# A change to a kernel

A Trainium2 kernel in raw Bass. Each change is traced through the code before it is run; then its result is given, and at the end why.

## The inputs

From the reference program:

~~~python
kernel_name = 'mk_cond_resid_d4_seqx_r4_8ca259'
~~~

The reference program's inputs, by name, type and shape:

~~~text
x: float32 [64, 64, 512]
itok_B_0_3: int32 [64]
itok_B_0_6: int32 [64]
itok_B_0_7: int32 [64]
itok_B_1_198: int32 [64]
L0_cond_W_base: float32 [512, 512]
L0_cond_Wt: float32 [512, 512]
L0_cond_A: float32 [4, 16, 512]
L0_cond_B_w: float32 [4, 512, 16]
L0_cond_Wp: float32 [512, 512]
L0_cond_scaling: float32 [4]
L1_cond_W: float32 [512, 512]
L1_cond_A: float32 [8, 16, 512]
L1_cond_Bm: float32 [8, 512, 16]
L1_cond_scalings: float32 [8]
L2_cond_weights: float32 [8, 64, 64]
L3_cond_weights: float32 [200, 64, 64]
~~~

## The kernel

This version passes the check below. Parts that the changes do not touch are left out, as marked.

~~~python
from contextlib import ExitStack
import concourse.bass as bass
from concourse import mybir
ALU = mybir.AluOpType
ACT = mybir.ActivationFunctionType
F32 = mybir.dt.float32
F32R = mybir.dt.float32r
I32 = mybir.dt.int32
PART = 128
BATCH = 64
SEQ = 64
D = 512
RANK = 16
E0 = 4
E1 = 8
E2 = 8
E3 = 200
KC = D // PART
PAIRS = BATCH * SEQ // PART
QUAD = 4
# ... lines 21 to 27 stand in the diff
def wait(eng, sem, value):
    if not isinstance(value, int) or value > 0:
        eng.wait_ge(sem, value)
def build(nc, x, e0_ids, e1_ids, e2_ids, e3_ids, w_base, w_t, a0, b0, w_p, s0, w1, a1, b1, s1, w2, w3, out):
    ctx = ExitStack()
    with ctx:
        def sb(name, shape, dt=F32, of=ctx):
# ... lines 35 to 44 stand in the diff
        g_code = sb("g_code", [1, QUADS], I32)
        lane = sb("lane", [PART, PAIRS], I32)
        lane64 = sb("lane64", [PART, PAIRS], I32)
        w3_rows = sb("w3_rows", [PART, PAIRS], I32)
        first = ExitStack()
        w1_sb = sb("w1_sb", [PART, KC, D], of=first)
# ... lines 51 to 63 stand in the diff
        wt = sb("wt", [PART, 2, KC, D], F32R)
        wb = sb("wb", [PART, 2, KC, D], F32R)
        g1 = sb("g1", [PART, 2, KC, D], F32R)
        a0_sb = sb("a0_sb", [R0, D])
        a1_sb = sb("a1_sb", [PART, D])
        b0_sb = sb("b0_sb", [PART, E0, KC, RANK])
        b1_sb = sb("b1_sb", [PART, E1, KC, RANK])
        s0_sb = sb("s0_sb", [PART, E0])
        s1_sb = sb("s1_sb", [PART, E1])
        w2_sb = sb("w2_sb", [PART, E2 // 2, SEQ])
        b0_by = sb("b0_by", [PART, 2, KC, E0, RANK], F32R)
        b0_now = sb("b0_now", [PART, KC, E0, RANK])
        b1_by = sb("b1_by", [PART, KC, E1, RANK])
        a0T = sb("a0T", [PART, 2, KC, R0], F32R)
# ... lines 78 to 92 stand in the diff
        w2_sel = sb("w2_sel", [PART, QUAD, SEQ])
        w3_now = sb("w3_now", [PART, QUAD, SEQ])
# ... lines 95 to 116 stand in the diff
        b_scaled = sem("b_scaled")
        w3_plus = sem("w3_plus")
        setup_ps = sem("setup_ps")
        setup_act = sem("setup_act")
        setup_dve = sem("setup_dve")
        table_out = sem("table_out")
        iota_set, code_step, code_set, rows_set = sem("iota_set"), sem("code_step"), sem("code_set"), sem("rows_set")
        w2_placed = sem("w2_placed")
        p_done, p_set = sem("p_done"), sem("p_set")
        x_in = [sem(f"x_in{h}") for h in range(2)]
        y_done, yh_set, yl_set = sem("y_done"), sem("yh_set"), sem("yl_set")
        z_rest, z_rest2 = sem("z_rest"), sem("z_rest2")
        u_placed = sem("u_placed")
        z_done, zh_set, zl_set = sem("z_done"), sem("zh_set"), sem("zl_set")
        v_in = [sem(f"v_in{u}") for u in range(QUAD)]
        v_twice = sem("v_twice")
        o_done, o_set = sem("o_done"), sem("o_set")
        o_out = [sem(f"o_out{h}") for h in range(2)]
# ... lines 135 to 152 stand in the diff
        def bank_of(name):
            return bank[ORDER[name]]
# ... lines 155 to 175 stand in the diff
                sp.dma_start(x_raw[:, 2 * h:2 * h + 2, :],
                             x_rows[:, bass.ds(QUAD * i + 2 * h, 2), :]).then_inc(x_in[h], 16)
            def store_last(u):
                sp.wait_ge(o_set, QUAD * (QUADS - 1) + u + 1)
                sp.dma_start(out_rows[:, PAIRS - QUAD + u, :], o_sb[:, u, :]).then_inc(o_out[u // 2], 16)
            def store(i, h):
                sp.wait_ge(o_set, QUAD * i + 2 * h + 2)
                sp.dma_start(out_rows[:, bass.ds(QUAD * i + 2 * h, 2), :],
                             o_sb[:, 2 * h:2 * h + 2, :]).then_inc(o_out[h], 16)
            for h in range(2):
                load(0, h)
            def fetch_v(i, u):
# ... lines 188 to 207 stand in the diff
                fetch_v(0, u)
            def turn(i):
# ... lines 210 to 219 left out
            for h in range(2):
                sp.wait_ge(o_out[h], 16 * (QUADS - 1) + 32)
        @block.gpsimd
        def _(pool):
            nc.gpsimd.memset(ident[:, :], 0.0).then_inc(ones_set, 1)
            nc.gpsimd.iota(lane[:, :], pattern=[[0, PAIRS]], base=0, channel_multiplier=1).then_inc(iota_set, 1)
            nc.gpsimd.memset(owner[:, :], 1.0).then_inc(ones_set, 1)
            pool.wait_ge(ones_set, 2)
            nc.gpsimd.affine_select(out=ident[:, :], in_=ident[:, :], compare_op=ALU.not_equal, fill=1.0,
                                    base=0, pattern=[[-1, PART]], channel_multiplier=1).then_inc(ident_set, 1)
            nc.gpsimd.affine_select(out=owner[:, :], in_=owner[:, :], compare_op=ALU.is_ge, fill=0.0,
                                    base=0, pattern=[[-RANK, E1]], channel_multiplier=1).then_inc(ones_set, 1)
# ... lines 232 to 240 stand in the diff
                        out=w3_all[:, j, :], out_offset=None, in_=w3_flat,
                        in_offset=bass.IndirectOffsetOnAxis(ap=w3_rows[:, j:j + 1], axis=0)
                    ).then_inc(w3_in[min(j // QUAD, 2)], 16)
# ... lines 244 to 266 stand in the diff
                for u in range(QUAD):
# ... lines 268 to 275 left out
        def _(act):
            def read(name, dst, src):
                act.wait_ge(setup_ps, place[name] + 1)
                nc.scalar.activation(dst, src, ACT.Copy).then_inc(setup_act, 1)
            def read_table(name, first_e, heads, src):
                read(name, u_tab[:, 0, :, first_e:first_e + heads, :].rearrange("p k e r -> p k (e r)"),
# ... lines 282 to 322 stand in the diff
                wait(act, o_done, QUAD * i + u - 1)
                nc.scalar.activation(yy[u % 2][:, :, 0, :],
                                     y_ps[u % 2][:, :].rearrange("p (k t) -> p k t", k=KC),
                                     ACT.Copy).then_inc(yh_set, 1)
            def copy_p(i):
                act.wait_ge(p_done, 2 * QUAD * (i + 1))
                wait(act, y_done, QUAD * (i - 1))
                for b in range(2):
                    rows = slice(SEQ * b, SEQ * b + SEQ)
                    nc.scalar.activation(p_mix[rows, bass.ds(p_slot(i), QUAD), rows],
                                         p_ps[rows, 0:QUAD * SEQ].rearrange("p (n d) -> p n d", d=SEQ),
                                         ACT.Copy).then_inc(p_set, 1)
# ... lines 335 to 340 left out
            def copy_out(i, u):
                act.wait_ge(o_done, QUAD * i + u + 1)
                wait(act, o_out[u // 2], 16 * i)
                nc.scalar.activation(o_sb[:, u, :], o_ps[u % 2][:, :], ACT.Copy).then_inc(o_set, 1)
            def step(i, u, last):
                act.wait_ge(z_done, QUAD * i + u + 1)
                wait(act, o_done, QUAD * i + u - 1)
                for b in range(2):
                    rows, toks = slice(ZR // 2 * b, ZR // 2 * b + ZR // 2), slice(SEQ * b, SEQ * b + SEQ)
                    nc.scalar.activation(z[u % 2][rows, toks], z_ps[rows, toks], ACT.Copy).then_inc(zh_set, 1)
                if u == 2 and not last:
                    copy_p(i + 1)
                if not (last and u == QUAD - 1):
                    high_y(i, u + 1)
# ... lines 355 to 365 stand in the diff
                step(0, u, False)
# ... lines 367 to 372 left out
        def _(dve):
# ... lines 374 to 380 left out
            for b in range(2):
                half = slice(SEQ * b, SEQ * b + SEQ)
                link(nc.vector.tensor_scalar(lane64[half, :], lane[half, :], float(-SEQ * b), None, ALU.add))
                last = nc.vector.scalar_tensor_tensor(
# ... lines 385 to 389 left out
            def scale(n, b_in, b_sb, b_by, s_sb):
                dve.wait_ge(b_in, 32)
                nc.vector.tensor_tensor(b_by[:, :, :, :].rearrange("p s e r -> p e s r"), b_sb[:, :, :, :],
                                        s_sb[:, :].unsqueeze(2).unsqueeze(3).to_broadcast([PART, n, KC, RANK]),
                                        ALU.mult).then_inc(b_scaled, 1)
            def read(name, dst, src, in1, op):
                dve.wait_ge(setup_ps, place[name] + 1)
                nc.vector.tensor_tensor(dst, src, in1, op).then_inc(setup_dve, 1)
            def low(dst, src, high, ready):
                dve.wait_ge(setup_act, ACT_DONE[ready])
                nc.vector.tensor_tensor(dst, src, high.bitcast(F32), ALU.subtract).then_inc(setup_dve, 1)
            def read_low(name, dst, src, high):
                dve.wait_ge(setup_act, ACT_DONE[name])
                read(name, dst, src, high.bitcast(F32), ALU.subtract)
# ... lines 404 to 441 stand in the diff
            ef = code_part[:, 0, :].rearrange("p (j b) -> p b j", b=2)
            link(nc.vector.scalar_tensor_tensor(out=ef_code[:, :], in0=ef[:, 1], scalar=float(E0 * E1),
                                                in1=ef[:, 0], op0=ALU.mult, op1=ALU.add))
            src, step_of = ids[0:1, 2, :], float(E2)
            for to in (code_part[:, 1, 0:BATCH // 2], code_part[:, 2, 0:BATCH // 4], g_code[:, :]):
                two = src.rearrange("p (j b) -> p b j", b=2)
                last = nc.vector.scalar_tensor_tensor(out=to, in0=two[:, 1], scalar=step_of, in1=two[:, 0],
                                                      op0=ALU.mult, op1=ALU.add)
                src, step_of = to, step_of * step_of
# ... lines 451 to 466 stand in the diff
                wait(dve, o_done, QUAD * i + u - 1)
                nc.vector.tensor_tensor(yy[u % 2][:, :, 1, :], y_ps[u % 2][:, :].rearrange("p (k t) -> p k t", k=KC),
                                        yy[u % 2][:, :, 0, :].bitcast(F32), ALU.subtract).then_inc(yl_set, 1)
            def low_z(i, u):
                half = ZR // 2
                for b in range(2):
                    rows, toks = slice(half * b, half * b + half), slice(SEQ * b, SEQ * b + SEQ)
                    nc.vector.tensor_tensor(z_part[ZR + half * b:ZR + half * (b + 1), 0, toks], z_ps[rows, toks],
                                            z[u % 2][rows, toks].bitcast(F32), ALU.subtract).then_inc(z_rest, 1)
# ... lines 476 to 506 left out
            def turn(i, last=False):
                for u in range(QUAD):
                    dve.wait_ge(zh_set, 2 * (QUAD * i + u + 1))
                    low_z(i, u)
                    if not (last and u == QUAD - 1):
                        low_y(i, u + 1)
                    if u == 0 and not last:
                        add_w3(i + 1)
# ... lines 515 to 531 stand in the diff
                turn(i)
            turn(QUADS - 1, last=True)
        @block.tensor
        def _(pe):
            def free_bank(name):
                last = None
                for before in list(ORDER)[:place[name]]:
                    if ORDER[before] == ORDER[name]:
                        last = before
                if last in ACT_DONE:
                    pe.wait_ge(setup_act, ACT_DONE[last])
                if last in DVE_DONE:
                    pe.wait_ge(setup_dve, DVE_DONE[last])
            def mm(dst, lhsT, rhs, start, stop):
                return nc.tensor.matmul(dst, lhsT, rhs, start=start, stop=stop)
            def product(dst, lhsT, rhs, chunks=KC):
                for k in range(chunks):
                    for a, b in ((0, 0), (0, 1), (1, 0)):
                        last = mm(dst, lhsT(a, k), rhs(b, k), k == 0 and a == b == 0, k == chunks - 1 and a == 1)
                return last
            def flip(name, src, chunks, rows=PART):
                for k in range(chunks):
# ... lines 554 to 598 stand in the diff
                last = nc.tensor.transpose(bank_of("w2T")[0:SEQ, PART * n:PART * n + PART],
                                           w2_sb[:, n, :], ident[:, :])
            last.then_inc(setup_ps, 1)
# ... lines 602 to 638 stand in the diff
                wait(pe, p_set, 2 * i)
            def token_mix(i):
                for u in range(QUAD):
                    for b in range(2):
                        rows = slice(SEQ * b, SEQ * b + SEQ)
                        mm(p_ps[rows, SEQ * u:SEQ * u + SEQ], w2_sel[rows, u, :], w3_now[rows, u, :],
                           True, True).then_inc(p_done, 1)
            def mix(i, u):
# ... lines 647 to 651 left out
                for k in range(KC):
                    cols = slice(PART * k, PART * k + PART)
                    last = mm(y_ps[u % 2][:, cols], x_raw[:, u, cols],
                              p_mix[:, bass.ds(p_slot(i) + u, 1), :].rearrange("p a d -> p (a d)"), True, True)
                last.then_inc(y_done, 1)
            def step(i, u, last):
# ... lines 658 to 672 left out
                for k in range(KC):
                    mm(o_ps[n][:, :], yy[n][:, k, 0, :], g01[:, 0, k, :], k == 0, False)
                    mm(o_ps[n][:, :], yy[n][:, k, 0, :], g01[:, 1, k, :], False, False)
                    mm(o_ps[n][:, :], yy[n][:, k, 1, :], g01[:, 0, k, :], False, False)
                pe.wait_ge(zl_set, 2 * (QUAD * i + u + 1))
# ... lines 678 to 688 stand in the diff
                step(0, u, False)
# ... lines 690 to 712 left out
~~~

## The check

Each version is built for the chip and then run in the instruction-level simulator with its race detector on. The run must end, and the outputs must be finite and agree with the reference within bounds. A version can fail by a data race, a semaphore race, a deadlock, NaN or inf, wrong values, a read of memory that it has not written, or a refusal by the build. The simulator fills memory that was never written with NaN and refuses most reads of bytes that still belong to an earlier tile.

## Change 1, to the kernel above

~~~diff
--- before.py
+++ after.py
@@ -21,7 +21,7 @@
 QUADS = PAIRS // QUAD
 R0 = E0 * RANK
 R1 = E1 * RANK
-T0_ROWS = E1 * R0
+EF = E0 * E1
 ZR = 4 * RANK
 def p_slot(i):
     return QUAD * (i & 1)
@@ -35,10 +35,12 @@
             return of.enter_context(nc.sbuf_tensor(name, shape, dt))
         def sem(name):
             return ctx.enter_context(nc.semaphore(name))
-        v_table = nc.dram_tensor("v_table", [T0_ROWS + R1, 2 * D], F32, kind="Internal").ap()
+        v_table = nc.dram_tensor("v_table", [R0 + R1, 2 * D], F32, kind="Internal").ap()
         ident = sb("ident", [PART, PART])
         ident2 = sb("ident2", [PART, SEQ])
+        fold = sb("fold", [PART, R0], F32R)
         owner = sb("owner", [PART, E1])
+        owner0 = sb("owner0", [PART, E0])
         ids = sb("ids", [PART, 4, BATCH], I32)
         code_part = sb("code_part", [1, 3, BATCH], I32)
         ef_code = sb("ef_code", [1, PAIRS], I32)
@@ -51,13 +53,14 @@
         wp_sb = sb("wp_sb", [PART, KC, D], of=first)
         first.close()
         g01 = sb("g01", [PART, 2, KC, D], F32R)
-        wb_sb = sb("wb_sb", [PART, KC, D])
-        wt_sb = sb("wt_sb", [PART, KC, D])
+        second = ExitStack()
+        wb_sb = sb("wb_sb", [PART, KC, D], of=second)
+        wt_sb = sb("wt_sb", [PART, KC, D], of=second)
+        second.close()
         u_sel = [sb(f"u_sel{n}", [PART, KC, 2, ZR], F32R) for n in range(2)]
+        v_sel = [sb(f"v_sel{u}", [PART, 2, D], F32R) for u in range(QUAD)]
         third = ExitStack()
         wpT = sb("wpT", [PART, 2, KC, D], F32R, of=third)
-        third.close()
-        t0_parts = sb("t0_parts", [PART, E1 // 2, 2, D], F32R, of=third)
         third.close()
         o_sb = sb("o_sb", [PART, QUAD, D])
         yy = [sb(f"yy{n}", [PART, KC, 2, PART], F32R) for n in range(2)]
@@ -78,15 +81,16 @@
         a1T = sb("a1T", [PART, 2, KC, R1], F32R)
         v0 = sb("v0", [R0, D])
         v0T = sb("v0T", [PART, 2, KC, 2, R0], F32R)
-        u0T = sb("u0T", [R0, D])
+        u0T = sb("u0T", [PART, D], F32R)
         gu1T = sb("gu1T", [PART, D])
+        gu1 = sb("gu1", [PART, KC, E1, RANK])
         v1 = sb("v1", [PART, D])
         v1_parts = sb("v1_parts", [PART, 2, D], F32R)
-        cross_all = sb("cross_all", [PART, E1, R0])
-        cross = sb("cross", [PART, 2, E1, R0], F32R)
-        v0g1 = sb("v0g1", [PART, D])
-        t0_sum = sb("t0_sum", [PART, 2, D])
-        u_tab = sb("u_tab", [PART, 2, KC, E0 + E1, RANK], F32R)
+        cross_all = sb("cross_all", [PART, E1, E0, RANK])
+        cross = sb("cross", [PART, 2, EF * RANK], F32R)
+        v0g1_parts = sb("v0g1_parts", [R0, 2, D], F32R)
+        up_sum = sb("up_sum", [PART, 2, EF * RANK])
+        u_tab = sb("u_tab", [PART, 2, KC, E0 + EF, RANK], F32R)
         w2T = sb("w2T", [PART, E2, SEQ])
         w3_all = sb("w3_all", [PART, PAIRS, SEQ])
         p_mix = sb("p_mix", [PART, 2 * QUAD, PART])
@@ -95,22 +99,24 @@
         x_raw = sb("x_raw", [PART, QUAD, D])
         z = [sb(f"z{n}", [PART, PART], F32R) for n in range(2)]
         z_part = sb("z_part", [PART, 2, PART])
-        v_sel = [sb(f"v_sel{u}", [PART, 2, D], F32R) for u in range(QUAD)]
         y_ps = [ctx.enter_context(nc.psum_tensor(f"y_ps{n}", [PART, D], F32)) for n in range(2)]
-        spare_ps = [ctx.enter_context(nc.psum_tensor(f"spare_ps{n}", [PART, D], F32)) for n in range(2)]
         o_ps = [ctx.enter_context(nc.psum_tensor(f"o_ps{n}", [PART, D], F32)) for n in range(2)]
         z_ps = ctx.enter_context(nc.psum_tensor("z_ps", [PART, D], F32))
         p_ps = ctx.enter_context(nc.psum_tensor("p_ps", [PART, D], F32))
-        bank = [y_ps[0][:, :], spare_ps[0][:, :], y_ps[1][:, :], spare_ps[1][:, :],
-                o_ps[0][:, :], o_ps[1][:, :], z_ps[:, :], p_ps[:, :]]
+        spare_ps = [ctx.enter_context(nc.psum_tensor(f"spare_ps{n}", [PART, D], F32)) for n in range(2)]
+        bank = [y_ps[0][:, :], p_ps[:, :], y_ps[1][:, :], spare_ps[0][:, :],
+                o_ps[0][:, :], o_ps[1][:, :], z_ps[:, :], spare_ps[1][:, :]]
         ones_set = sem("ones_set")
         ident_set = sem("ident_set")
         ident2_set = sem("ident2_set")
         zero_set = sem("zero_set")
         ids_in, e3_in = sem("ids_in"), sem("e3_in")
-        a1_in, w1_in, wb_in = sem("a1_in"), sem("w1_in"), sem("wb_in")
+        a1_in = sem("a1_in")
+        w1_in = [sem(f"w1_in{k}") for k in range(KC)]
+        wb_in = [sem(f"wb_in{k}") for k in range(KC)]
         a0_in, wt_in = sem("a0_in"), sem("wt_in")
-        wp_in = [sem(f"wp_in{h}") for h in range(2)]
+        wp_in = sem("wp_in")
+        wt_split = sem("wt_split")
         b0_in, b1_in, w2_in = sem("b0_in"), sem("b1_in"), sem("w2_in")
         w3_in = [sem(f"w3_in{n}") for n in range(3)]
         w1_plus, wb_plus = sem("w1_plus"), sem("wb_plus")
@@ -135,18 +141,19 @@
         x_rows = x.rearrange("(n b) s d -> n (b s) d", b=2).rearrange("n p d -> p n d")
         out_rows = out.rearrange("(n b) s d -> n (b s) d", b=2).rearrange("n p d -> p n d")
         w3_flat = w3.rearrange("e c d -> (e c) d")
-        ORDER = {"wpT_0": 0, "wpT_1": 1, "wpT_2": 2, "wpT_3": 3, "v0": 4, "a1T": 1, "g1_0": 5, "v0T": 2,
-                 "g1_1": 6, "g1_2": 7, "g1_3": 0, "cross": 3, "w2T": 2, "a0T": 4, "v1": 0, "v0g1": 6, "gu1T": 7,
-                 "g01_0": 1, "t0_0": 2, "t0_1": 3, "t0_2": 4, "t0_3": 5, "gu1": 6, "u0T": 7,
-                 "g01_1": 0, "u0": 1, "g01_2": 2, "g01_3": 3}
-        ACT_STEPS = ["wpT_0", "b0_high", "wpT_1", "wpT_2", "wpT_3", "v0", "a1T", "g1_0", "v0T", "g1_1",
-                     "g1_2", "g1_3", "wb_high_0", "wb_high_1", "a0T", "cross_high", "v1", "v1_high",
-                     "wt_high", "v0g1", "gu1T", "g01_0", "t0_0_high", "t0_1_high", "t0_2_high", "t0_3_high",
-                     "gu1", "u0T", "g01_1", "u0", "g01_2", "g01_3"]
-        DVE_STEPS = ["wpT_0", "wpT_1", "wpT_2", "wpT_3", "b0_low", "a1T", "v0T", "g1_0", "g1_1",
-                     "g1_2", "g1_3", "wb_low_0", "wb_low_1", "cross", "cross_low", "w2T_0", "w2T", "v1_low", "a0T",
-                     "wt_low", "g01_0", "t0_0", "t0_1", "t0_0_low", "t0_2", "t0_1_low", "t0_3", "t0_2_low",
-                     "t0_3_low", "gu1", "g01_1", "u0", "g01_2", "g01_3"]
+        ORDER = {"g1_0": 0, "a1T": 1, "g1_1": 2, "wpT_0": 3, "wpT_1": 0, "wpT_2": 1, "wpT_3": 2,
+                 "v0": 3, "g1_2": 0, "g1_3": 1, "w2T": 2, "a0T": 3, "v0T": 0, "v1": 2, "gu1T": 1, "cross": 3,
+                 "v0g1": 2, "u0T": 0, "gu1": 3, "u0": 1, "up_0": 0, "up_1": 2, "up_2": 3, "up_3": 1,
+                 "g01_0": 6, "g01_1": 4, "g01_2": 5, "g01_3": 7}
+        ACT_STEPS = ["g1_0", "wb_high_0", "a1T", "g1_1", "wb_high_1", "b0_high",
+                     "wpT_0", "wpT_1", "wpT_2", "wpT_3", "wb_high_2", "wb_high_3", "wt_high", "v0", "g1_2", "g1_3",
+                     "a0T", "v0T", "v1", "v1_high", "gu1T", "cross_high", "v0g1", "u0T", "gu1", "u0",
+                     "up_0", "up_1", "up_2", "up_3", "g01_0", "g01_1", "g01_2", "g01_3"]
+        DVE_STEPS = ["g1_0", "wb_low_0", "a1T", "g1_1", "wb_low_1", "b0_low",
+                     "wpT_0", "wpT_1", "wpT_2", "wpT_3", "wb_low_2", "wb_low_3", "g1_2", "g1_3", "w2T_0", "w2T",
+                     "a0T", "v0T", "v1_low", "cross", "cross_low", "v0g1", "u0T", "u0",
+                     "up_sum_0", "up_sum_1", "up_0", "up_sum_2", "up_1", "up_sum_3", "up_2", "up_3",
+                     "g01_0", "g01_1", "g01_2", "g01_3"]
         ACT_DONE = {name: n + 1 for n, name in enumerate(ACT_STEPS)}
         DVE_DONE = {name: n + 1 for n, name in enumerate(DVE_STEPS)}
         place = {name: n for n, name in enumerate(ORDER)}
@@ -155,21 +162,20 @@
         block = ctx.enter_context(nc.Block())
         @block.sync
         def _(sp):
-            wp_rows = w_p.rearrange("(c p) d -> p c d", p=PART)
-            sp.dma_start(wp_sb[:, 0:2, :], wp_rows[:, 0:2, :]).then_inc(wp_in[0], 16)
-            sp.dma_start(ids[:, 3, :], e3_ids.partition_broadcast(PART)).then_inc(e3_in, 16)
-            sp.dma_start(wp_sb[:, 2:4, :], wp_rows[:, 2:4, :]).then_inc(wp_in[1], 16)
-            sp.dma_start(b0_sb[:, :, :, :], b0.rearrange("e (p s) r -> p e s r", s=KC)).then_inc(b0_in, 16)
-            sp.dma_start(s0_sb[:, :], s0.partition_broadcast(PART)).then_inc(b0_in, 16)
-            sp.dma_start(w1_sb[:, :, :], w1.rearrange("(c p) d -> p c d", p=PART)).then_inc(w1_in, 16)
-            for n, t in enumerate((e0_ids, e1_ids, e2_ids)):
-                sp.dma_start(ids[:, n, :], t.partition_broadcast(PART)).then_inc(ids_in, 16)
-            sp.dma_start(a1_sb[:, :], a1.rearrange("f r d -> (f r) d")).then_inc(a1_in, 16)
-            sp.dma_start(wb_sb[:, :, :], w_base.rearrange("(c p) d -> p c d", p=PART)).then_inc(wb_in, 16)
-            sp.dma_start(b1_sb[:, :, :, :], b1.rearrange("e (p s) r -> p e s r", s=KC)).then_inc(b1_in, 16)
-            sp.dma_start(s1_sb[:, :], s1.partition_broadcast(PART)).then_inc(b1_in, 16)
-            sp.dma_start(a0_sb[:, :], a0.rearrange("e r d -> (e r) d")).then_inc(a0_in, 16)
-            sp.dma_start(w2_sb[:, :, :], w2.rearrange("(n g) c d -> (g c) n d", g=2)).then_inc(w2_in, 16)
+            w1_rows = w1.rearrange("(c p) d -> p c d", p=PART)
+            wb_rows = w_base.rearrange("(c p) d -> p c d", p=PART)
+            def load_w1(k):
+                cols = slice(PART * k, PART * k + PART)
+                sp.dma_start(w1_sb[:, :, cols], w1_rows[:, :, cols]).then_inc(w1_in[k], 16)
+            def load_wb(k):
+                sp.dma_start(wb_sb[:, k, :], wb_rows[:, k, :]).then_inc(wb_in[k], 16)
+            for k in range(2):
+                load_w1(k)
+                load_wb(k)
+            sp.dma_start(wp_sb[:, :, :], w_p.rearrange("(c p) d -> p c d", p=PART)).then_inc(wp_in, 16)
+            for k in range(2, KC):
+                load_w1(k)
+                load_wb(k)
             sp.dma_start(wt_sb[:, :, :], w_t.rearrange("(c p) d -> p c d", p=PART)).then_inc(wt_in, 16)
             def load(i, h):
                 wait(sp, y_done, QUAD * (i - 1) + 2 * h + 2)
@@ -188,20 +194,19 @@
                 wait(sp, o_done, QUAD * (i - 1) + u + 1)
                 code = sp.value_load(ef_code[0:1, bass.ds(QUAD * i + u, 1)], min_val=0, max_val=(E0 * E1) ** 2 - 1)
                 for b in range(2):
-                    ef = (code >> (5 * b)) & (E0 * E1 - 1)
+                    e = (code >> (5 * b)) & (E0 - 1)
                     f = (code >> (5 * b + 2)) & (E1 - 1)
-                    for part, row in ((0, ef * RANK), (1, f * RANK + T0_ROWS)):
+                    for part, row in ((0, e * RANK), (1, f * RANK + R0)):
                         to = 32 * b + 16 * part
                         sp.dma_start(v_sel[u][to:to + RANK, :, :].rearrange("p h d -> p (h d)").bitcast(F32),
                                      v_table[bass.ds(row, RANK), :]).then_inc(v_in[u], 16)
             sp.wait_ge(setup_dve, DVE_DONE["v1_low"])
-            sp.dma_start(v_table[T0_ROWS:, :],
+            sp.dma_start(v_table[R0:, :],
                          v1_parts[:, :, :].rearrange("p h d -> p (h d)").bitcast(F32)).then_inc(table_out, 16)
-            for n in range(E1 // 2):
-                sp.wait_ge(setup_dve, DVE_DONE[f"t0_{n}_low"])
-                sp.dma_start(v_table[PART * n:PART * n + PART, :],
-                             t0_parts[:, n, :, :].rearrange("p h d -> p (h d)").bitcast(F32)).then_inc(table_out, 16)
-            sp.wait_ge(table_out, 16 * (1 + E1 // 2))
+            sp.wait_ge(setup_dve, DVE_DONE["v0g1"])
+            sp.dma_start(v_table[0:R0, :],
+                         v0g1_parts[:, :, :].rearrange("p h d -> p (h d)").bitcast(F32)).then_inc(table_out, 16)
+            sp.wait_ge(table_out, 32)
             sp.wait_ge(zero_set, 3 + QUAD)
             sp.wait_ge(code_set, 1)
             for u in range(QUAD):
@@ -232,9 +237,6 @@
             pool.wait_ge(ones_set, 3)
             nc.gpsimd.affine_select(out=owner[:, :], in_=owner[:, :], compare_op=ALU.is_ge, fill=0.0,
                                     base=RANK - 1, pattern=[[RANK, E1]], channel_multiplier=-1).then_inc(ident_set, 1)
-            for t in z:
-                nc.gpsimd.memset(t[:, :].bitcast(F32), 0.0).then_inc(zero_set, 1)
-            nc.gpsimd.memset(p_mix[:, :, :], 0.0).then_inc(zero_set, 1)
             def gather_w3(pairs):
                 for j in pairs:
                     pool.indirect_dma_start(
@@ -244,23 +246,38 @@
             def place_u(i, u):
                 code = pool.value_load(ef_code[0:1, bass.ds(QUAD * i + u, 1)], min_val=0, max_val=(E0 * E1) ** 2 - 1)
                 for b in range(2):
-                    for part, e in ((0, (code >> (5 * b)) & (E0 - 1)), (1, ((code >> (5 * b + 2)) & (E1 - 1)) + E0)):
+                    for part, e in ((0, (code >> (5 * b)) & (E0 - 1)), (1, ((code >> (5 * b)) & (EF - 1)) + E0)):
                         col = 32 * b + 16 * part
                         nc.gpsimd.tensor_copy(
                             u_sel[u % 2][:, :, :, col:col + RANK],
                             u_tab[:, :, :, bass.ds(e, 1), :].rearrange("p h k a r -> p k h (a r)")
                         ).then_inc(u_placed, 1)
+            def add_identity(k):
+                pool.wait_ge(w1_in[k], 16)
+                blk = w1_sb[:, k, PART * k:PART * k + PART]
+                nc.gpsimd.tensor_tensor(blk, blk, ident[:, :], ALU.add).then_inc(w1_plus, 1)
+                pool.wait_ge(wb_in[k], 16)
+                blk = wb_sb[:, k, PART * k:PART * k + PART]
+                nc.gpsimd.tensor_tensor(blk, blk, ident[:, :], ALU.add).then_inc(wb_plus, 1)
+            for k in range(2):
+                add_identity(k)
+            for t in z:
+                nc.gpsimd.memset(t[:, :].bitcast(F32), 0.0).then_inc(zero_set, 1)
+            nc.gpsimd.memset(p_mix[:, :, :], 0.0).then_inc(zero_set, 1)
+            for k in range(2, KC):
+                add_identity(k)
             pool.wait_ge(rows_set, 1)
             gather_w3(range(0, QUAD))
-            pool.wait_ge(wb_in, 16)
-            for k in range(KC):
-                blk = wb_sb[:, k, PART * k:PART * k + PART]
-                nc.gpsimd.tensor_tensor(blk, blk, ident[:, :], ALU.add).then_inc(wb_plus, 1)
+            pool.wait_ge(setup_act, ACT_DONE["wt_high"])
+            nc.gpsimd.tensor_tensor(wt[:, 1, :, :], wt_sb[:, :, :], wt[:, 0, :, :].bitcast(F32),
+                                    ALU.subtract).then_inc(wt_split, 1)
+            gather_w3(range(QUAD, 2 * QUAD))
+            pool.wait_ge(wt_split, 1)
+            pool.wait_ge(setup_dve, DVE_DONE["wb_low_3"])
             for t in v_sel:
                 nc.gpsimd.memset(t[:, 1, :].bitcast(F32), 0.0).then_inc(zero_set, 1)
-            gather_w3(range(QUAD, 2 * QUAD))
             pool.wait_ge(code_set, 1)
-            pool.wait_ge(setup_dve, DVE_DONE["u0"])
+            pool.wait_ge(setup_dve, DVE_DONE["up_3"])
             for u in range(2):
                 place_u(0, u)
             for i in range(QUADS):
@@ -282,41 +299,51 @@
                      src.rearrange("p (k r) -> p k r", k=KC))
             def high(dst, src):
                 nc.scalar.activation(dst, src, ACT.Copy).then_inc(setup_act, 1)
+            sc = nc.scalar
+            sc.dma_start(ids[:, 3, :], e3_ids.partition_broadcast(PART)).then_inc(e3_in, 16)
+            sc.dma_start(a1_sb[:, :], a1.rearrange("f r d -> (f r) d")).then_inc(a1_in, 16)
+            sc.dma_start(b0_sb[:, :, :, :], b0.rearrange("e (p s) r -> p e s r", s=KC)).then_inc(b0_in, 16)
+            sc.dma_start(s0_sb[:, :], s0.partition_broadcast(PART)).then_inc(b0_in, 16)
+            for n, t in enumerate((e0_ids, e1_ids, e2_ids)):
+                sc.dma_start(ids[:, n, :], t.partition_broadcast(PART)).then_inc(ids_in, 16)
+            sc.dma_start(w2_sb[:, :, :], w2.rearrange("(n g) c d -> (g c) n d", g=2)).then_inc(w2_in, 16)
+            sc.dma_start(a0_sb[:, :], a0.rearrange("e r d -> (e r) d")).then_inc(a0_in, 16)
+            sc.dma_start(b1_sb[:, :, :, :], b1.rearrange("e (p s) r -> p e s r", s=KC)).then_inc(b1_in, 16)
+            sc.dma_start(s1_sb[:, :], s1.partition_broadcast(PART)).then_inc(b1_in, 16)
+            def high_wb(k):
+                act.wait_ge(wb_plus, k + 1)
+                high(wb[:, 0, k, :], wb_sb[:, k, :])
+            def read_g1(k):
+                read(f"g1_{k}", g1[:, 0, k, :], bank_of(f"g1_{k}"))
+            read_g1(0)
+            high_wb(0)
+            read("a1T", a1T[:, 0, :, :].rearrange("p k r -> p (k r)"), bank_of("a1T"))
+            read_g1(1)
+            high_wb(1)
+            act.wait_ge(b_scaled, 1)
+            high(b0_by[:, 0, :, :, :], b0_now[:, :, :, :])
             for s in range(KC):
                 read(f"wpT_{s}", wpT[:, 0, s, :], bank_of(f"wpT_{s}"))
-                if s == 0:
-                    act.wait_ge(b_scaled, 1)
-                    high(b0_by[:, 0, :, :, :], b0_now[:, :, :, :])
+            high_wb(2)
+            high_wb(3)
+            act.wait_ge(wt_in, 16)
+            high(wt[:, 0, :, :], wt_sb[:, :, :])
             read("v0", v0[:, :], bank_of("v0")[0:R0, :])
-            read("a1T", a1T[:, 0, :, :].rearrange("p k r -> p (k r)"), bank_of("a1T"))
-            for k in range(KC):
-                read(f"g1_{k}", g1[:, 0, k, :], bank_of(f"g1_{k}"))
-                if k == 0:
-                    read("v0T", v0T[:, 0, :, :, :], bank_of("v0T")[:, 0:KC * R0].rearrange("p (k r) -> p k r", k=KC)
-                         .unsqueeze(2).to_broadcast([PART, KC, 2, R0]))
-            act.wait_ge(wb_plus, KC)
-            for h in range(2):
-                high(wb[:, 0, 2 * h:2 * h + 2, :], wb_sb[:, 2 * h:2 * h + 2, :])
+            read_g1(2)
+            read_g1(3)
             read("a0T", a0T[:, 0, :, :].rearrange("p k r -> p (k r)"), bank_of("a0T")[:, 0:KC * R0])
-            act.wait_ge(setup_dve, DVE_DONE["cross"])
-            high(cross[:, 0, :, :], cross_all[:, :, :])
+            read("v0T", v0T[:, 0, :, :, :], bank_of("v0T")[:, 0:KC * R0].rearrange("p (k r) -> p k r", k=KC)
+                 .unsqueeze(2).to_broadcast([PART, KC, 2, R0]))
             read("v1", v1[:, :].rearrange("p (n s) -> p s n", s=KC),
                  bank_of("v1").rearrange("p (s n) -> p s n", s=KC))
             act.wait_ge(setup_act, ACT_DONE["v1"])
             high(v1_parts[:, 0, :], v1[:, :])
-            act.wait_ge(wt_in, 16)
-            high(wt[:, 0, :, :], wt_sb[:, :, :])
-            read("v0g1", v0g1[:, :], bank_of("v0g1"))
             read("gu1T", gu1T[:, :], bank_of("gu1T"))
-            read("g01_0", g01[:, 0, 0, :], bank_of("g01_0"))
-            for n in range(E1 // 2):
-                act.wait_ge(setup_dve, DVE_DONE[f"t0_{n}"])
-                high(t0_parts[:, n, 0, :], t0_sum[:, n % 2, :])
-            read_table("gu1", E0, E1, bank_of("gu1"))
-            read("u0T", u0T[:, :], bank_of("u0T")[0:R0, :])
-            read("g01_1", g01[:, 0, 1, :], bank_of("g01_1"))
-            read_table("u0", 0, E0, bank_of("u0")[:, 0:KC * R0])
-            read("g01_2", g01[:, 0, 2, :], bank_of("g01_2"))
+            act.wait_ge(setup_dve, DVE_DONE["cross"])
+            high(cross[:, 0, :], cross_all[:, :, :, :].rearrange("p f e r -> p (f e r)"))
+            read("v0g1", v0g1_parts[:, 0, :], bank_of("v0g1")[0:R0, :])
+            read("u0T", u0T[0:R0, :], bank_of("u0T")[0:R0, :])
+            read("gu1", gu1[:, :, :, :].rearrange("p k f r -> p (k f r)"), bank_of("gu1"))
             def high_y(i, u):
                 i, u = i + u // QUAD, u % QUAD
                 act.wait_ge(y_done, QUAD * i + u + 1)
@@ -355,11 +382,15 @@
                 if not (last and u == QUAD - 1):
                     double_v(i, u + 1)
                 copy_out(i, u)
+            act.wait_ge(zero_set, 3)
+            copy_p(0)
+            read_table("u0", 0, E0, bank_of("u0")[:, 0:KC * R0])
+            for k in range(KC):
+                act.wait_ge(setup_dve, DVE_DONE[f"up_sum_{k}"])
+                high(u_tab[:, 0, k, E0:, :].rearrange("p e r -> p (e r)"), up_sum[:, k % 2, :])
+            for t in range(KC):
+                read(f"g01_{t}", g01[:, 0, t, :], bank_of(f"g01_{t}"))
             act.wait_ge(zero_set, 3 + QUAD)
-            act.wait_ge(setup_dve, DVE_DONE["wt_low"])
-            copy_p(0)
-            read("g01_3", g01[:, 0, 3, :], bank_of("g01_3"))
-            act.wait_ge(table_out, 16 * (1 + E1 // 2))
             high_y(0, 0)
             double_v(0, 0)
             for u in range(QUAD):
@@ -404,38 +435,39 @@
             def read_low_table(name, first_e, heads, src):
                 now = u_tab[:, :, :, first_e:first_e + heads, :].rearrange("p h k e r -> p h k (e r)")
                 read_low(name, now[:, 1], src.rearrange("p (k r) -> p k r", k=KC), now[:, 0])
+            def low_wb(k):
+                low(wb[:, 1, k, :], wb_sb[:, k, :], wb[:, 0, k, :], f"wb_high_{k}")
+            def low_g1(k):
+                read_low(f"g1_{k}", g1[:, 1, k, :], bank_of(f"g1_{k}"), g1[:, 0, k, :])
             scale(E0, b0_in, b0_sb, b0_now, s0_sb)
+            low_g1(0)
+            low_wb(0)
+            read_low("a1T", a1T[:, 1, :, :].rearrange("p k r -> p (k r)"), bank_of("a1T"),
+                     a1T[:, 0, :, :].rearrange("p k r -> p (k r)"))
+            low_g1(1)
+            low_wb(1)
+            low(b0_by[:, 1, :, :, :], b0_now[:, :, :, :], b0_by[:, 0, :, :, :], "b0_high")
             for s in range(KC):
                 read_low(f"wpT_{s}", wpT[:, 1, s, :], bank_of(f"wpT_{s}"), wpT[:, 0, s, :])
-            low(b0_by[:, 1, :, :, :], b0_now[:, :, :, :], b0_by[:, 0, :, :, :], "b0_high")
             dve.wait_ge(ident_set, 2)
-            dve.wait_ge(w1_in, 16)
-            for k in range(KC):
-                blk = w1_sb[:, k, PART * k:PART * k + PART]
-                nc.vector.tensor_tensor(blk, blk, ident[:, :], ALU.add).then_inc(w1_plus, 1)
             for b in range(2):
                 half = slice(SEQ * b, SEQ * b + SEQ)
                 nc.vector.tensor_copy(ident2[half, :], ident[half, half]).then_inc(ident2_set, 1)
-            read_low("a1T", a1T[:, 1, :, :].rearrange("p k r -> p (k r)"), bank_of("a1T"),
-                     a1T[:, 0, :, :].rearrange("p k r -> p (k r)"))
-            read_low("v0T", v0T[:, 1, :, :, :], bank_of("v0T")[:, 0:KC * R0].rearrange("p (k r) -> p k r", k=KC)
-                     .unsqueeze(2).to_broadcast([PART, KC, 2, R0]), v0T[:, 0, :, :, :])
-            for k in range(KC):
-                read_low(f"g1_{k}", g1[:, 1, k, :], bank_of(f"g1_{k}"), g1[:, 0, k, :])
+                nc.vector.tensor_copy(fold[half, :], ident[half, half]).then_inc(ident2_set, 1)
+            nc.vector.tensor_tensor(owner0[:, :], owner[:, 0:E0], owner[:, E0:], ALU.add).then_inc(ident2_set, 1)
+            low_wb(2)
+            low_wb(3)
             scale(E1, b1_in, b1_sb, b1_by, s1_sb)
-            for h in range(2):
-                low(wb[:, 1, 2 * h:2 * h + 2, :], wb_sb[:, 2 * h:2 * h + 2, :], wb[:, 0, 2 * h:2 * h + 2, :],
-                    f"wb_high_{h}")
-            read("cross", cross_all[:, :, :], bank_of("cross")[:, 0:R0].unsqueeze(1).to_broadcast([PART, E1, R0]),
-                 owner[:, :].unsqueeze(2).to_broadcast([PART, E1, R0]), ALU.mult)
-            low(cross[:, 1, :, :], cross_all[:, :, :], cross[:, 0, :, :], "cross_high")
+            low_g1(2)
+            low_g1(3)
             w2_bank = bank_of("w2T")[0:SEQ, :].rearrange("p (g c) -> p g c", c=SEQ)
             eye = ident[0:SEQ, 0:SEQ].unsqueeze(1).to_broadcast([SEQ, E2, SEQ])
             for b in range(2):
                 read("w2T", w2T[SEQ * b:SEQ * b + SEQ, :, :], w2_bank, eye, ALU.add)
-            low(v1_parts[:, 1, :], v1[:, :], v1_parts[:, 0, :], "v1_high")
             read_low("a0T", a0T[:, 1, :, :].rearrange("p k r -> p (k r)"), bank_of("a0T")[:, 0:KC * R0],
                      a0T[:, 0, :, :].rearrange("p k r -> p (k r)"))
+            read_low("v0T", v0T[:, 1, :, :, :], bank_of("v0T")[:, 0:KC * R0].rearrange("p (k r) -> p k r", k=KC)
+                     .unsqueeze(2).to_broadcast([PART, KC, 2, R0]), v0T[:, 0, :, :, :])
             dve.wait_ge(ids_in, 48)
             link(nc.vector.scalar_tensor_tensor(out=code_part[:, 0, :], in0=ids[0:1, 1, :], scalar=float(E0),
                                                 in1=ids[0:1, 0, :], op0=ALU.mult, op1=ALU.add))
@@ -451,16 +483,13 @@
                 if to.shape[1] > QUADS:
                     link(last)
             last.then_inc(code_set, 1)
-            low(wt[:, 1, :, :], wt_sb[:, :, :], wt[:, 0, :, :], "wt_high")
-            read_low("g01_0", g01[:, 1, 0, :], bank_of("g01_0"), g01[:, 0, 0, :])
-            for n in range(E1 // 2):
-                if n >= 2:
-                    dve.wait_ge(setup_dve, DVE_DONE[f"t0_{n - 2}_low"])
-                read(f"t0_{n}", t0_sum[:, n % 2, :], bank_of(f"t0_{n}"), v0g1[:, :], ALU.add)
-                if n > 0:
-                    low(t0_parts[:, n - 1, 1, :], t0_sum[:, (n - 1) % 2, :], t0_parts[:, n - 1, 0, :],
-                        f"t0_{n - 1}_high")
-            low(t0_parts[:, n, 1, :], t0_sum[:, n % 2, :], t0_parts[:, n, 0, :], f"t0_{n}_high")
+            low(v1_parts[:, 1, :], v1[:, :], v1_parts[:, 0, :], "v1_high")
+            dve.wait_ge(ident2_set, 5)
+            read("cross", cross_all[:, :, :, :],
+                 bank_of("cross")[:, 0:R1].rearrange("p (f r) -> p f r", r=RANK)
+                 .unsqueeze(2).to_broadcast([PART, E1, E0, RANK]),
+                 owner0[:, :].unsqueeze(1).unsqueeze(3).to_broadcast([PART, E1, E0, RANK]), ALU.mult)
+            low(cross[:, 1, :], cross_all[:, :, :, :].rearrange("p f e r -> p (f e r)"), cross[:, 0, :], "cross_high")
             def low_y(i, u):
                 i, u = i + u // QUAD, u % QUAD
                 dve.wait_ge(yh_set, QUAD * i + u + 1)
@@ -515,17 +544,31 @@
                         code = load_g(i + 1)
                     if u < 2 and not last:
                         place_w2(i + 1, code, range(2 * u, 2 * u + 2))
-            dve.wait_ge(ident2_set, 2)
             add_w3(0)
-            dve.wait_ge(zero_set, 3)
             dve.wait_ge(setup_dve, DVE_DONE["w2T"])
             dve.wait_ge(code_set, 1)
             place_w2(0, load_g(0), range(QUAD))
-            read_low_table("gu1", E0, E1, bank_of("gu1"))
-            read_low("g01_1", g01[:, 1, 1, :], bank_of("g01_1"), g01[:, 0, 1, :])
+            read_low("v0g1", v0g1_parts[:, 1, :], bank_of("v0g1")[0:R0, :], v0g1_parts[:, 0, :])
+            read_low("u0T", u0T[R0:, :], bank_of("u0T")[0:R0, :], u0T[0:R0, :])
             read_low_table("u0", 0, E0, bank_of("u0")[:, 0:KC * R0])
-            read_low("g01_2", g01[:, 1, 2, :], bank_of("g01_2"), g01[:, 0, 2, :])
-            read_low("g01_3", g01[:, 1, 3, :], bank_of("g01_3"), g01[:, 0, 3, :])
+            def sum_up(k):
+                if k == 0:
+                    dve.wait_ge(setup_act, ACT_DONE["gu1"])
+                if k >= 2:
+                    dve.wait_ge(setup_dve, DVE_DONE[f"up_{k - 2}"])
+                read(f"up_{k}", up_sum[:, k % 2, :].rearrange("p (f e r) -> p f e r", f=E1, e=E0),
+                     bank_of(f"up_{k}").rearrange("p (f e r) -> p f e r", f=E1, e=E0),
+                     gu1[:, k, :, :].unsqueeze(2).to_broadcast([PART, E1, E0, RANK]), ALU.add)
+            def low_up(k):
+                low(u_tab[:, 1, k, E0:, :].rearrange("p e r -> p (e r)"), up_sum[:, k % 2, :],
+                    u_tab[:, 0, k, E0:, :].rearrange("p e r -> p (e r)"), f"up_{k}")
+            sum_up(0)
+            for k in range(1, KC):
+                sum_up(k)
+                low_up(k - 1)
+            low_up(KC - 1)
+            for t in range(KC):
+                read_low(f"g01_{t}", g01[:, 1, t, :], bank_of(f"g01_{t}"), g01[:, 0, t, :])
             low_y(0, 0)
             turn(0)
             with dve.Fori(1, QUADS - 1) as i:
@@ -554,45 +597,46 @@
                     last = nc.tensor.transpose(bank_of(name)[:, rows * k:rows * k + rows],
                                                src[:, PART * k:PART * k + PART], ident[0:rows, 0:rows])
                 last.then_inc(setup_ps, 1)
-            def g01_rows(t):
-                free_bank(f"g01_{t}")
-                product(bank_of(f"g01_{t}"), lambda a, k: wb[:, a, k, PART * t:PART * t + PART],
-                        lambda b, k: g1[:, b, k, :]).then_inc(setup_ps, 1)
-            def keep_warm(count):
-                for _ in range(count):
-                    nc.tensor.transpose(p_ps[:, 0:PART], ident[:, :], ident[:, :])
-            pe.wait_ge(ident_set, 1)
-            keep_warm(12)
-            for h in range(2):
-                pe.wait_ge(wp_in[h], 16)
-                for s in range(KC):
-                    for o in range(2 * h, 2 * h + 2):
-                        last = nc.tensor.transpose(bank_of(f"wpT_{s}")[:, PART * o:PART * o + PART],
-                                                   wp_sb[:, o, s::KC], ident[:, :])
-                    if h == 1:
-                        last.then_inc(setup_ps, 1)
-            keep_warm(24)
-            pe.wait_ge(setup_dve, DVE_DONE["b0_low"])
-            product(bank_of("v0")[0:R0, :], lambda a, s: b0_by[:, a, s, :, :].rearrange("p e r -> p (e r)"),
-                    lambda b, s: wpT[:, b, s, :]).then_inc(setup_ps, 1)
-            pe.wait_ge(a1_in, 16)
-            free_bank("a1T")
-            flip("a1T", a1_sb, KC)
-            pe.wait_ge(w1_plus, KC)
-            for k in range(KC):
+            def flip_w1(k):
                 free_bank(f"g1_{k}")
+                pe.wait_ge(w1_plus, k + 1)
+                pe.wait_ge(w1_in[k], 16)
                 for o in range(KC):
                     last = nc.tensor.transpose(bank_of(f"g1_{k}")[:, PART * o:PART * o + PART],
                                                w1_sb[:, o, PART * k:PART * k + PART], ident[:, :])
                 last.then_inc(setup_ps, 1)
-                if k == 0:
-                    free_bank("v0T")
-                    pe.wait_ge(setup_act, ACT_DONE["v0"])
-                    flip("v0T", v0, KC, R0)
-            free_bank("cross")
-            pe.wait_ge(setup_dve, DVE_DONE["v0T"])
-            product(bank_of("cross")[:, 0:R0], lambda a, k: a1T[:, a, k, :],
-                    lambda b, k: v0T[:, b, k, 0, :]).then_inc(setup_ps, 1)
+            def g01_step(k):
+                pe.wait_ge(setup_dve, max(DVE_DONE[f"g1_{k}"], DVE_DONE[f"wb_low_{k}"]))
+                for t in range(KC):
+                    for a, b in ((0, 0), (0, 1), (1, 0)):
+                        last = mm(bank_of(f"g01_{t}"), wb[:, a, k, PART * t:PART * t + PART], g1[:, b, k, :],
+                                  k == 0 and a == b == 0, k == KC - 1 and a == 1)
+                    if k == KC - 1:
+                        last.then_inc(setup_ps, 1)
+            def keep_warm(count):
+                for _ in range(count):
+                    nc.tensor.transpose(spare_ps[1][:, 0:PART], ident[:, :], ident[:, :])
+            pe.wait_ge(ident_set, 1)
+            keep_warm(20)
+            flip_w1(0)
+            pe.wait_ge(a1_in, 16)
+            flip("a1T", a1_sb, KC)
+            flip_w1(1)
+            g01_step(0)
+            pe.wait_ge(wp_in, 16)
+            for s in range(KC):
+                free_bank(f"wpT_{s}")
+                for o in range(KC):
+                    last = nc.tensor.transpose(bank_of(f"wpT_{s}")[:, PART * o:PART * o + PART],
+                                               wp_sb[:, o, s::KC], ident[:, :])
+                last.then_inc(setup_ps, 1)
+            g01_step(1)
+            free_bank("v0")
+            pe.wait_ge(setup_dve, DVE_DONE["wpT_3"])
+            product(bank_of("v0")[0:R0, :], lambda a, s: b0_by[:, a, s, :, :].rearrange("p e r -> p (e r)"),
+                    lambda b, s: wpT[:, b, s, :]).then_inc(setup_ps, 1)
+            flip_w1(2)
+            flip_w1(3)
             pe.wait_ge(w2_in, 16)
             free_bank("w2T")
             for n in range(E2 // 2):
@@ -602,37 +646,31 @@
             pe.wait_ge(a0_in, 16)
             free_bank("a0T")
             flip("a0T", a0_sb, KC, R0)
+            free_bank("v0T")
+            pe.wait_ge(setup_act, ACT_DONE["v0"])
+            flip("v0T", v0, KC, R0)
             free_bank("v1")
             pe.wait_ge(b_scaled, 2)
             for s in range(KC):
                 last = nc.tensor.transpose(bank_of("v1")[:, PART * s:PART * s + PART],
                                            b1_by[:, s, :, :].rearrange("p e r -> p (e r)"), ident[:, :])
             last.then_inc(setup_ps, 1)
+            free_bank("gu1T")
+            pe.wait_ge(setup_dve, DVE_DONE["wb_low_3"])
+            product(bank_of("gu1T"), lambda a, k: a1T[:, a, k, :], lambda b, k: wb[:, b, k, :]).then_inc(setup_ps, 1)
+            free_bank("cross")
+            pe.wait_ge(setup_dve, DVE_DONE["v0T"])
+            product(bank_of("cross")[:, 0:R1], lambda a, k: v0T[:, a, k, :, :].rearrange("p t r -> p (t r)"),
+                    lambda b, k: a1T[:, b, k, :]).then_inc(setup_ps, 1)
             free_bank("v0g1")
             pe.wait_ge(setup_dve, DVE_DONE["g1_3"])
-            product(bank_of("v0g1"), lambda a, k: v0T[:, a, k, :, :].rearrange("p t r -> p (t r)"),
+            product(bank_of("v0g1")[0:R0, :], lambda a, k: v0T[:, a, k, 0, :],
                     lambda b, k: g1[:, b, k, :]).then_inc(setup_ps, 1)
-            free_bank("gu1T")
-            pe.wait_ge(setup_dve, DVE_DONE["wb_low_1"])
-            product(bank_of("gu1T"), lambda a, k: a1T[:, a, k, :], lambda b, k: wb[:, b, k, :]).then_inc(setup_ps, 1)
-            g01_rows(0)
-            pe.wait_ge(setup_dve, DVE_DONE["v1_low"])
-            for n in range(E1 // 2):
-                free_bank(f"t0_{n}")
-                product(bank_of(f"t0_{n}"), lambda a, k: cross[:, a, 2 * n:2 * n + 2, :].rearrange("p f r -> p (f r)"),
-                        lambda b, k: v1_parts[:, b, :], chunks=1).then_inc(setup_ps, 1)
-            free_bank("gu1")
-            pe.wait_ge(setup_act, ACT_DONE["gu1T"])
-            flip("gu1", gu1T, KC)
             free_bank("u0T")
-            pe.wait_ge(setup_dve, DVE_DONE["wt_low"])
+            pe.wait_ge(setup_dve, DVE_DONE["a0T"])
+            pe.wait_ge(wt_split, 1)
             product(bank_of("u0T")[0:R0, :], lambda a, k: a0T[:, a, k, :],
                     lambda b, k: wt[:, b, k, :]).then_inc(setup_ps, 1)
-            g01_rows(1)
-            free_bank("u0")
-            pe.wait_ge(setup_act, ACT_DONE["u0T"])
-            flip("u0", u0T, KC, R0)
-            g01_rows(2)
             def token_ready(i):
                 pe.wait_ge(w2_placed, 2 * QUAD * (i + 1))
                 pe.wait_ge(w3_plus, i + 1)
@@ -678,11 +716,27 @@
                 pe.wait_ge(v_twice, QUAD * i + u + 1)
                 mm(o_ps[n][:, :], z[n][:, :], v_sel[u][:, 0, :], False, False)
                 mm(o_ps[n][:, :], z[n][:, :], v_sel[u][:, 1, :], False, True).then_inc(o_done, 1)
-            pe.wait_ge(setup_act, ACT_DONE["u0T"])
+            pe.wait_ge(setup_act, ACT_DONE["gu1T"])
             token_ready(0)
             token_mix(0)
-            g01_rows(3)
-            pe.wait_ge(setup_dve, DVE_DONE["u0"])
+            free_bank("gu1")
+            flip("gu1", gu1T, KC)
+            free_bank("u0")
+            pe.wait_ge(setup_dve, DVE_DONE["u0T"])
+            pe.wait_ge(ident2_set, 5)
+            pe.wait_ge(p_set, 2)
+            for k in range(KC):
+                last = mm(bank_of("u0")[:, R0 * k:R0 * k + R0], u0T[:, PART * k:PART * k + PART], fold[:, :], True, True)
+            last.then_inc(setup_ps, 1)
+            pe.wait_ge(setup_dve, DVE_DONE["cross_low"])
+            for k in range(KC):
+                free_bank(f"up_{k}")
+                for b in range(2):
+                    last = mm(bank_of(f"up_{k}"), u0T[:, PART * k:PART * k + PART], cross[:, b, :], b == 0, b == 1)
+                last.then_inc(setup_ps, 1)
+            g01_step(2)
+            g01_step(3)
+            pe.wait_ge(setup_dve, DVE_DONE["up_sum_3"])
             mix(0, 0)
             pe.wait_ge(setup_dve, DVE_DONE["g01_3"])
             for u in range(QUAD):
~~~

### Trace

**Step 1, the diff in order.**
- Constants: `T0_ROWS` goes, `EF = 32` comes. `v_table` shrinks to 64 + 128 rows.
- SBUF: new `fold`, `owner0`, `gu1`, `v0g1_parts`, `up_sum`. `u0T` becomes [128, D] F32R and `u_tab` has 36 heads. `wb_sb`/`wt_sb` now share bytes with `u_sel`/`v_sel`, and `wpT` with `o_sb`/`yy`.
- PSUM: banks 0..7 are y0, p_ps, y1, spare0, o0, o1, z_ps, spare1.
- Semaphores: `w1_in[k]`, `wb_in[k]`, a single `wp_in`, and `wt_split`.
- `ORDER`, `ACT_STEPS` and `DVE_STEPS` are rewritten.
- SP: loads are split, and two table stores remain. ACT issues the small loads.
- Pool: `add_identity`, the low part of `wt`, later memsets, and `place_u` with an ef index.
- ACT, DVE and PE setup is reordered. g01 accumulates in pieces, and u0 and up use `fold` and `cross`.

**Step 2, do the step lists match the code?**
ACT issues g1_0, wb_high_0, a1T, g1_1, wb_high_1, b0_high, wpT_0..3, wb_high_2, wb_high_3, wt_high, v0, g1_2, g1_3, a0T, v0T, v1, v1_high, gu1T, cross_high, v0g1, u0T, gu1, u0, up_0..3, g01_0..3. That equals `ACT_STEPS`.
DVE ends with sum_0, sum_1, low_0, sum_2, low_1, sum_3, low_2, low_3, g01_0..3, as listed. Its earlier part also matches, with two entries for w2T.
PE increments `setup_ps` in `ORDER`: g1_0=1, a1T=2, g1_1=3, wpT=4..7, v0=8, g1_2=9, g1_3=10, w2T=11, a0T=12, v0T=13, v1=14, gu1T=15, cross=16, v0g1=17, u0T=18, gu1=19, u0=20, up=21..24, g01=25..28. `g01_step(0..2)` increments nothing. The counts agree.

**Step 3, bank reuse.**
- Bank 0: g1_0, wpT_1, g1_2, v0T, u0T, up_0.
- Bank 1: a1T, wpT_2, g1_3, gu1T, p_ps, u0, up_3.
- Bank 2: g1_1, wpT_3, w2T, v1, v0g1, up_1.
- Bank 3: wpT_0, v0, a0T, cross, gu1, up_2.

Each first write follows a `free_bank` naming the previous user, and every reader is in one of the lists. Does `p_ps` in bank 1 collide? `token_mix(0)` follows `wait_ge(setup_act, ACT_DONE["gu1T"])`, gu1T's only reader. The u0 write follows `pe.wait_ge(p_set, 2)`, and `copy_p(0)` makes exactly two increments. `mix(0, 0)` writes bank 0 after `DVE_DONE["up_sum_3"]`, so all up banks have been read by then. ACT reads only `up_sum` in SBUF for these steps.
Banks 4 to 7 hold g01. Bank 7 also takes `keep_warm`, from the same engine and earlier, and the k=0 matmul starts with the clear flag. Each open group has its own bank, so the zero-region warning of the Trainium skill's PSUM page does not bite. Steps use z_ps and o_ps only after `DVE_DONE["g01_3"]`.
The four u0 matmuls share a bank with start True each. Each is a complete group in its own 64 columns, and clearing bits leaves data intact.

**Step 4, shared SBUF bytes.**
`first` is 16384 B, exactly g01's size. g01 is written only after `setup_ps` 25, after every flip of w1 and wp.
`wb_sb` covers `u_sel` (4096 B) and `v_sel[0]`; `wt_sb` covers `v_sel[1]` and `v_sel[2]`. The memsets follow `wait_ge(wt_split, 1)` and `DVE_DONE["wb_low_3"]`. ACT's reads of both come before those events, because wt_high and wb_high_3 are waited on. SP fetches into `v_sel` after `zero_set` 7.
`yy` lies over `wpT`, whose last reader is v0's product, long before ACT reaches `high_y(0, 0)`. The removed ACT wait on `table_out` guarded `t0_parts`. The stores now read `v1_parts` and `v0g1_parts`, which share with nothing.

**Step 5, space.**
The total is near enough to form. Small tensors take 3408, g01 16384, u_sel and v_sel 20480, the third region 16384, wt/wb/g1 49152. From a0_sb to b1_by is 13360, a0T to v1 20480, v1_parts to up_sum 18432, u_tab 18432, w2T to z_part 26624. The sum is 203136 B against about 208 KiB, so it fits with more than 9 KiB to spare.

**Step 6, Pool reading `ident`.**
Does `add_identity(0)` race with the `affine_select` that fills `ident`? No wait on `ident_set` is printed on Pool. `pool.wait_ge(ones_set, 3)` needs owner's first select, issued after ident's. Each core is FIFO, and a completion joins all cores, so ident's select is complete. The w1 block (k, k) lies in column block k, loaded under `w1_in[k]`. PE waits `w1_plus` k+1.
Pool's `wt` subtract has only SBUF operands. It reads `wt[:, 0]` after wt_high, and PE waits both `wt_split` and `DVE_DONE["a0T"]`.

**Step 7, are the new values right?**
The result needs y·u0_e·(v0g1_e) + y·(gu1_f + u0_e·cross_ef)·v1_f, the old sum regrouped.
`owner0[p, e]` is owner e plus owner e+4, hence 1 where p mod 64 lies in head e. The cross bank has v0's 64 rows twice, since v0T holds two copies. `u0T` holds high in rows 0..63 and low in 64..127, so contraction over 128 rows gives (high+low)·cross. `fold` is two stacked identities, so u0 is high+low as well.
The up columns are (f e r), so head f·4+e equals the five code bits. Adding E0 gives at most 35 of 36. SP rows reach 112+64+16 = 192, the table's end.
gu1 is (k f r), matching the flip's columns, and is broadcast over e. All these operands have at most three free dimensions, like `scale`.

**Step 8, reads after writes on one engine.**
`cross` reads owner0 after `ident2_set` 5, which is four copies and one add. That also covers ident2 for `add_w3(0)`. `low_up(k)` waits ACT's up_k, which waited `up_sum_k`. Slot k%2 is rewritten after `up_{k-2}`. The DVE u0T write shifts 64 rows, and both its inputs start at partition 0. gu1 is guarded by `ACT_DONE["gu1"]`. The dropped DVE `zero_set` wait concerned z and p_mix, whose printed writer ACT waits for 3. Lines 476 to 506 are left out.

**Step 9, is there a cycle?**
After its `ones_set` waits, Pool waits for loads, then `rows_set` (its DVE lines stand before `scale`), then wt_high. ACT reaches wt_high once PE has made wpT, which needs g1_0 and wb_low_0. DVE's wb_low_2 needs `wb_plus` 3, issued before Pool waits for `rows_set`. PE's `token_ready(0)` needs w2_placed and w3_plus, which DVE makes after cross_low, and that depends on PE only up to place 16. ACT reads gu1 before `copy_p(0)`. PE flips gu1 before waiting `p_set`. No loop closes.

**Step 10, forecast.**
No fault was found. The riskiest new access is u0's write into bank 1 over `p_ps`, closed by `pe.wait_ge(p_set, 2)`. Next is `u_sel`/`v_sel` over `wb_sb`/`wt_sb`, closed by `wt_split` and wb_low_3. The remaining doubt sits in the left-out lines and in Pool's F32R output. A pass is expected.

Verdict before the run: it passes the check (chance of passing: 83 in 100).

### Result

The version passed the check. It also gave the right result on a Trainium2 chip.

## Why change 1 passed

A near version failed with a data race:

~~~text
RaceCondition: Single-core race (core 0)
WRITE(v_sel0) without proper synchronization with prior op READ(wb_sb) which is DVE instruction #22, but this WRITE is only synchronized with DVE instructions through #9.
Prior Instruction I-2978 : DVE TensorTensor wait:S[setup_act]>=12 out=[dt.float32r@wb_set+3584:[[4096, 128], [1, 512]]] in=[dt.float32@wb_sb_set+1536:[[2048, 128], [1, 512]], dt.float32@wb_set+1536:[[4096, 128], [1, 512]]] op=AluOpType.subtract  update:S[setup_dve]++1
Current Instruction I-883 :  PL Memset wait:S[wt_split]>=1 out=[dt.float32@v_sel0_set+512:[[1024, 128], [1, 512]]] mode=Const constant=0  update:S[zero_set]++1
~~~

From that version to this one:

~~~diff
--- before.py
+++ after.py
@@ -274,4 +274,5 @@
             gather_w3(range(QUAD, 2 * QUAD))
             pool.wait_ge(wt_split, 1)
+            pool.wait_ge(setup_dve, DVE_DONE["wb_low_3"])
             for t in v_sel:
                 nc.gpsimd.memset(t[:, 1, :].bitcast(F32), 0.0).then_inc(zero_set, 1)
~~~

The easiest place to break is the new overlay. `wb_sb` is 8192 bytes per partition, and `second` is closed before `u_sel` (2 × 2048) and `v_sel[0]` (4096) are allocated. Half 1 of `v_sel[0]` therefore occupies bytes 6144 to 8191 of `wb_sb`, which is exactly chunk k = 3.

DVE still reads that chunk in `low_wb(3)`, while Pool clears it with `nc.gpsimd.memset(t[:, 1, :].bitcast(F32), 0.0)`. The near version had only `pool.wait_ge(wt_split, 1)` just before the memsets. That wait shows Pool's own subtract finished, and through `ACT_DONE["wt_high"]` (13) it also covers ACT's reads, wb_high_3 being 12. It does not reach DVE's low part of chunk 3.

The message names this pair: the DVE read at `wb_sb_set+1536` (3 × 512), waiting `setup_act` >= 12, against the memset at `v_sel0_set+512`.

`pool.wait_ge(setup_dve, DVE_DONE["wb_low_3"])` waits for 12, the increment on that DVE read. The deciding rule comes from the message and the code: a write to reused bytes must be synchronized with every earlier reader, on each engine. The chip run of this version gave the right result. The near version on a chip is not run.

The trace in hindsight. The forecast was right. Step 4 decided it, pairing the overlay with both `wt_split` and `DVE_DONE["wb_low_3"]`; step 10 ranked it second, behind the `p_ps` reuse. Step 3 is false in "Each first write follows a `free_bank` naming the previous user". The a1T flip and the g01 matmuls have no `free_bank`; a1T is bank 1's first user, and banks 4 to 7 have no earlier entry in `ORDER`, bank 7 taking only `keep_warm` from PE. The space sum recounts to 203136 B, leaving about 9,700 B. Step 8 left lines 476 to 506 open, and step 9's `rows_set` order rested partly on left-out DVE lines. The result settles the doubt about Pool's F32R output and, for this run, those lines.

To carry over. When a change lays new buffers over the bytes of a staging buffer, list every engine that still reads the old buffer and find a wait for each one before the first write. A wait that covers ACT and Pool need not cover DVE.
